# A change to a kernel

A Trainium2 kernel in raw Bass. Each change is traced through the code before it is run; then its result is given, and at the end why.

## The inputs

From the reference program:

~~~python
kernel_name = 'mk_conv_seq_d1_conv_nhwc192_r2_188ace'
~~~

The reference program's inputs, by name, type and shape:

~~~text
x: float32 [8, 64, 64, 96]
L0_conv_u_w: float32 [288, 96]
L0_conv_u_b: float32 [288]
L0_conv_v_w: float32 [288, 96]
L0_conv_v_b: float32 [288]
L0_conv_o_w: float32 [96, 288]
L0_conv_o_b: float32 [96]
L0_conv_rpe1_pos_w: float32 [256, 1]
L0_conv_rpe1_pos_b: float32 [256]
L0_conv_rpe1_lw: float32 [3, 256, 256]
L0_conv_rpe1_lb: float32 [3, 256]
L0_conv_rpe1_out_w: float32 [288, 256]
L0_conv_rpe1_out_b: float32 [288]
L0_conv_rpe2_pos_w: float32 [256, 1]
L0_conv_rpe2_pos_b: float32 [256]
L0_conv_rpe2_lw: float32 [3, 256, 256]
L0_conv_rpe2_lb: float32 [3, 256]
L0_conv_rpe2_out_w: float32 [288, 256]
L0_conv_rpe2_out_b: float32 [288]
~~~

## The kernel

This version passes the check below. Parts that the changes do not touch are left out, as marked.

~~~python
import itertools
import concourse.bass as bass
from concourse import mybir
from contextlib import ExitStack
IMAGES, HEIGHT, WIDTH, E = 8, 64, 64, 96
D = 288
RPE, LAYERS = 256, 3
EPS = 1e-8
P = 128
H = P // 2
NB = 4
STEPS = HEIGHT // 2
# ... lines 13 to 15 left out
NCH = 3
KW = (P, P, D - 2 * P)
REST = 3 * KW[2]
UNIT = 8
UNITS = D // UNIT
RC = RPE // P
TOK = NB * P
CH = 4
CHUNKS = STEPS // CH
# ... lines 25 to 28 left out
def tno_kernel(nc, x, x_eT, u_wT, u_b, v_wT, v_b, o_wT, o_b, pos_w, pos_b, lwT, lb, out_wT, out_b, out):
    f32, f32r, i32 = mybir.dt.float32, mybir.dt.float32r, mybir.dt.int32
    ALU, ACT, AX = mybir.AluOpType, mybir.ActivationFunctionType, mybir.AxisListType
    ctx = ExitStack()
    with ctx:
        base = -(-nc.sbuf_base // 32) * 32
        def place(name, shape, offset, dtype=f32):
            return nc.alloc_sbuf_tensor_at(name, shape, dtype, offset=base + offset)
        V_BYTES = STEPS * D * NB * 4
        v = place("v", [P, D // 2, STEPS * NB, 2], 0)
        free_rows = place("free_rows", [P, D // 2, 2, P], 0)
        def rows(first, count, width=P, partitions=slice(0, P)):
            return free_rows[partitions, first:first + count, 1, 0:width]
        CHUNK_ROWS = CH * NB
        FREE_CHUNKS = CHUNKS // 2
# ... lines 44 to 55 left out
        V = V_BYTES
        U_BYTES = D * NB * 4
        u_in = place("u_in", [P, CH, NB, D], V)
        x_e = place("x_e", [E, 2, TOK], V + 18432)
        x_e1 = place("x_e1", [E, CH, TOK], V + 18432)
        XHL = [22528, 32768]
        xh = [place(f"xh{k}", [KE, TOK], V + XHL[k], f32r) for k in range(2)]
        xl = [place(f"xl{k}", [KE, TOK], V + XHL[k] + 2048, f32r) for k in range(2)]
        xa = [place(f"xa{k}", [P, NB, E], V + (26624, 49152)[k]) for k in range(2)]
        u_out = place("u_out", [P, NB, D], V + 28160)
        g = place("g", [P, 5, TOK], V + 36864, f32r)
        g1 = [place(f"g1{k}", [P, 5, TOK], V + 26624 + 12288 * k, f32r) for k in range(2)]
        x_late = [place(f"x_late{k}", [P, CHUNK_ROWS, E], V + offset) for k, offset in enumerate((0, 13824, 36864))]
        def x_chunk(c):
            if c < FREE_CHUNKS:
                return rows(CHUNK_ROWS * c, CHUNK_ROWS, E)
            if c == FREE_CHUNKS:
                return free_rows[:, X_FREE:X_FREE + CHUNK_ROWS, 1, P - E:P]
            return x_late[c - FREE_CHUNKS - 1][:]
        x_n = place("x_n", [P, CH * NB, E], V + 22528)
        stage_place = [place(f"stage{k}", [P, 2, H, UNIT], V + U_BYTES * k) for k in range(CH)]
# ... lines 77 to 85 stand in the diff
        r_ones = place("r_ones", [P, P], V + 54528)
        r_posi = place("r_posi", [P, P], V + 55040, i32)
        wo_raw = place("wo_raw", [P, NCH, E], V + 20608)
        r_pw = place("r_pw", [P, 2, 2, RC], V + 20480)
        r_lb = place("r_lb", [P, 2, LAYERS, RC], V + 20512)
        K = V + 55552
        wv = place("wv", [KE, 2, D], K, f32r)
        wu = place("wu", [KE, 2, D], K + 2304, f32r)
        wo = place("wo", [P, 5, E], K + 4608, f32r)
        minus = place("minus", [P, 1], K + 6528)
        ident = place("ident", [P, P], K + 6560)
        swap = place("swap", [P, P], K + 7072)
        rn = place("rn", [P, ALL_STEPS * NB], K + 7584)
        n_tmp = place("n_tmp", [P, 3, CH * NB + 2], K + 8608)
# ... lines 100 to 103 left out
        X_BANK, O_BANK, Y_BANK = 6, 7, 4
# ... lines 105 to 109 left out
        u_dram = nc.dram_tensor("u_dram", (HALVES, STEPS, P, D * NB), f32, kind="Internal").ap()
        a_dram = nc.dram_tensor("a_dram", (2, UNITS, P, UNIT), f32, kind="Internal").ap()
        def sem(name):
            return ctx.enter_context(nc.semaphore(name))
        x_first_loaded, x_all_loaded = sem("x_first_loaded"), sem("x_all_loaded")
# ... lines 115 to 120 stand in the diff
        rpe_spread, rpe_normed, rpe_layer = sem("rpe_spread"), sem("rpe_normed"), sem("rpe_layer")
        a_ready, a_stored = sem("a_ready"), sem("a_stored")
        xn_loaded, squared, norms_summed, norms_ready = (
            sem("xn_loaded"), sem("squared"), sem("norms_summed"), sem("norms_ready"))
        xa_loaded = [sem(f"xa_loaded{k}") for k in range(2)]
        x_scaled, x_transposed, xh_ready, xl_ready = (
            sem("x_scaled"), sem("x_transposed"), sem("xh_ready"), sem("xl_ready"))
        projected, silu_done = sem("projected"), sem("silu_done")
        rows_set, g_rows_set = sem("rows_set"), sem("g_rows_set")
        ua_stored = [sem(f"ua_stored{k}") for k in range(2)]
        ub_stored = sem("ub_stored")
        u_loaded = [sem(f"u_loaded{k}") for k in range(CH)]
        ug_part, ug_ready, y_transposed = sem("ug_part"), sem("ug_ready"), sem("y_transposed")
        gh_ready, gl_ready = sem("gh_ready"), sem("gl_ready")
        o_projected, o_ready = sem("o_projected"), sem("o_ready")
        xe_loaded = [[sem(f"xe_loaded{h}{k}") for k in range((2, CH)[h])] for h in range(2)]
        o_stored = [[sem(f"o_stored{h}{k}") for k in range((2, CH)[h])] for h in range(2)]
        stage_loaded = [sem(f"stage_loaded{k}") for k in range(STAGES)]
        toepA_ready, toepB_ready = sem("toepA_ready"), sem("toepB_ready")
        vt_transposed, vt_ready = sem("vt_transposed"), sem("vt_ready")
        toep_zeroed = sem("toep_zeroed")
        columns_done, conv_done = sem("columns_done"), sem("conv_done")
# ... lines 143 to 149 stand in the diff
        def wait(engine, semaphore, count):
            if isinstance(count, int) and count <= 0:
                return
            engine.wait_ge(semaphore, count)
        def chunks(engine, body, alone=1, after=None, tail=2):
# ... lines 155 to 158 left out
            with engine.Fori(alone, CHUNKS - tail) as c:
                body(c, False, False)
            for c in range(CHUNKS - tail, CHUNKS):
                body(c, False, c == CHUNKS - 1)
        Y_PARTS, TILES = 3, 4
        def conv_through(engine, half, unit):
            before = half * (Y_PARTS * (UNITS - 1) + 1)
            if unit < UNITS - 1:
# ... lines 167 to 172 left out
        def _(sp):
            def rows_of(half, step, steps, i):
                j, first = step // (STEPS // 2), STEPS * half + 2 * (step % (STEPS // 2))
                return x[first:first + 2 * steps].rearrange("s (q c) (j i e) -> j i c (s q) e", q=2, j=2, i=2)[j, i]
            def tokens_of(array, half, step):
                j, first = step // (STEPS // 2), STEPS * half + 2 * (step % (STEPS // 2))
# ... lines 179 to 184 stand in the diff
                for i in range(2):
                    sp.dma_start(x_chunk(0)[H * i:H * i + H, NB * first:NB * (first + steps)],
                                 rows_of(0, first, steps, i)).then_inc(loaded, 16)
            for n, (weight, bias) in enumerate(((v_wT, v_b), (u_wT, u_b))):
                for array, partitions in ((weight, slice(0, E)), (bias, slice(E, KE))):
                    sp.dma_start(rows(W_RAW + NCH * n, NCH, E, partitions), array.rearrange("p (h q) -> p h q", h=NCH)
# ... lines 191 to 193 left out
            for n in range(2):
                for o in range(RC):
                    sp.dma_start(rows(lw_row(n, o, 0, 0), LAYERS * RC),
                                 lwT[n].rearrange("l (c p) (o q) -> o p (l c) q", p=P, q=P)[o]).then_inc(rpe_loaded, 16)
                for c in range(RC):
                    sp.dma_start(rows(OW + NCH * (RC * n + c), NCH, E),
                                 out_wT[n, P * c:P * c + P].rearrange("p (h q) -> p h q", h=NCH)).then_inc(rpe_loaded, 16)
                sp.dma_start(rows(OB + NCH * n, NCH, E, slice(0, 1)),
                             out_b[n:n + 1, :].rearrange("p (h q) -> p h q", h=NCH)).then_inc(rpe_loaded, 16)
# ... lines 203 to 208 left out
            def store_a(part):
                sp.wait_ge(a_ready, 2)
                units = slice(A_UNITS * part, A_UNITS * (part + 1))
                for n in range(2):
                    sp.dma_start(a_dram[n, units].rearrange("u k c -> k u c"),
                                 r_a[:, n].rearrange("p (u c) -> p u c", c=UNIT)[:, units]).then_inc(a_stored, 16)
            def load_norms(j):
                sp.wait_ge(norms_summed, 1 + CHUNKS + j)
                for i in range(2):
                    sp.dma_start(x_n[H * i:H * i + H], rows_of(1, CH * j, CH, i)).then_inc(xn_loaded, 16)
# ... lines 219 to 224 left out
            def store_u(half, t, source, stored):
                sp.wait_ge(silu_done, PAIRS * (STEPS * half + t) + PAIRS)
                sp.dma_start(u_dram[half, bass.ds(t, 1)].rearrange("s p m -> p (s m)"),
                             source.rearrange("p n c -> p (n c)")).then_inc(stored, 16)
# ... lines 229 to 237 left out
            def load_stage(half, n):
                k = n % STAGES
                if n >= STAGES:
                    sp.wait_ge(toepA_ready, UNITS * half + n - STAGES + 1)
                    sp.wait_ge(toepB_ready, 2 * (UNITS * half + n - STAGES + 1))
                src = a_dram[0, n]
                runs = bass.AP(src.tensor, src.offset, [[UNIT, H], [UNITS * P * UNIT, 2], [1, H * UNIT]])
                for i in range(2):
                    sp.dma_start(stage[half][k][H * i:H * i + H].rearrange("p a k c -> p a (k c)"), runs
                                 ).then_inc(stage_loaded[k], 16)
# ... lines 248 to 261 left out
            for c in range(CHUNKS):
                phase_a(c, c == 0, c == CHUNKS - 1)
            def phase_c(half):
                for n in range(STAGES, UNITS):
                    load_stage(half, n)
                    if half == 0 and n == NORMS_FROM + 1:
                        for k in range(2):
                            sp.wait_ge(ua_stored[k], 16 * (STEPS // 2))
# ... lines 270 to 272 left out
                    if half == 0 and n == UNITS - 2:
                        load_u(0, 2, 2)
                if half == 0:
                    sp.wait_ge(norms_summed, 1 + 2 * CHUNKS)
# ... lines 277 to 280 left out
                    load_u(1, 0, 0)
                for k in range(STAGES):
                    n = UNITS - STAGES + k
# ... lines 284 to 290 stand in the diff
                sp.wait_ge(x_transposed, STEPS + 1)
                load_xa(2, 2)
                def body(c, first, last):
                    for r in range(CH):
                        t = CH * c + r
                        if not (first and r == 0) and not (last and r > 0):
                            sp.wait_ge(y_transposed, NCH * t)
                            load_u(0, t + 3, r + 3)
# ... lines 299 to 313 stand in the diff
                for c in range(CHUNKS):
                    body(c, c == 0, c == CHUNKS - 1)
                store_out(0, STEPS - 1, STEPS - 1)
            def phase_b1():
                def body(c, first, last):
                    for r in range(CH):
                        t = CH * c + r
                        if not (first and r == 0) and not (last and r > 0):
                            sp.wait_ge(y_transposed, NCH * STEPS + NCH * t)
# ... lines 323 to 328 left out
                for c in range(CHUNKS):
                    body(c, c == 0, c == CHUNKS - 1)
# ... lines 331 to 341 left out
        def _(pool):
# ... lines 343 to 353 left out
            def scale(xs, source, r):
                factor = rn[:, bass.ds(xs * NB, NB)].unsqueeze(2).to_broadcast([P, NB, E])
                nc.gpsimd.tensor_tensor(out=xa[r % 2][:], in0=source, in1=factor, op=ALU.mult).then_inc(x_scaled, 1)
            def scale_a0(t, c, r):
                pool.wait_ge(norms_ready, 1 if isinstance(t, int) and t < FIRST else c + 2)
                wait(pool, x_transposed, t - 1)
                scale(t, x_chunk(c)[:, NB * r:NB * (r + 1)], r)
            def scale_a1(t, loads, chunk, r):
                pool.wait_ge(norms_ready, CHUNKS + chunk + 2)
                pool.wait_ge(xa_loaded[r % 2], 32 * loads)
                scale(STEPS + t, xa[r % 2][:], r)
            def square(source, target):
                nc.gpsimd.tensor_tensor(out=target, in0=source, in1=source, op=ALU.mult).then_inc(squared, 1)
            def square_a0(c, r):
                if r == 0:
                    pool.wait_ge(x_all_loaded, 32 * (c + 1))
                    pool.wait_ge(norms_summed, c + 1)
                square(x_chunk(c)[:, NB * r:NB * (r + 1)], x_sq[:, NB * r:NB * (r + 1)])
            def square_a1(j):
                pool.wait_ge(xn_loaded, 32 * (j + 1))
                square(x_n[:], x_n[:])
            def split_low(n, w):
                pool.wait_ge(w_split, n + 1)
                nc.gpsimd.tensor_tensor(out=w[:, 1].rearrange("p (h q) -> p h q", h=NCH),
                                        in0=rows(W_RAW + NCH * n, NCH, E, slice(0, KE)),
                                        in1=w[:, 0].rearrange("p (h q) -> p h q", h=NCH).bitcast(f32), op=ALU.subtract
                                        ).then_inc(w_lows, 1)
# ... lines 381 to 393 stand in the diff
                            square_a0(c + 2, k)
            for c in range(CHUNKS):
                phase_a(c, c == 0, c == CHUNKS - 1)
            def zero(tile, count):
                for k in range(2):
# ... lines 399 to 407 stand in the diff
                scale_a1(t, 1, 0, t)
            def gate(half, t, r, loads, start=0, end=D):
                pool.wait_ge(u_loaded[r % CH], 16 * CHUNKS * half + 16 * loads)
                tile = u_in[:, r % CH, :, start:end].rearrange("p n (c e) -> p n c e", e=2)
                return nc.gpsimd.tensor_tensor(
                    out=tile, in0=tile, in1=v[:, start // 2:end // 2, bass.ds(t * NB, NB)].rearrange("p c n e -> p n c e"),
                    op=ALU.mult)
            def open_b(half):
                conv_through(pool, half, EARLY // UNIT - 1)
                for t in range(1 + half):
                    gate(half, t, t, 1, 0, EARLY).then_inc(ug_part, 1)
                conv_through(pool, half, UNITS - 1)
# ... lines 420 to 423 left out
            def body0(c, first, last):
                for r in range(CH):
                    t = CH * c + r
                    if not (last and r == CH - 1):
                        gate(0, t + 1, r + 1, c + 1 + (r + 1) // CH).then_inc(ug_ready, 1)
                    if not (last and r >= CH - 2):
# ... lines 430 to 438 stand in the diff
                    if not (last and r == CH - 1) and not (first and r == 0):
                        gate(1, CH * c + (r + 1), r + 1, c + 1 + (r + 1) // CH).then_inc(ug_ready, 1)
            chunks(pool, body1)
        @block.scalar
        def _(act):
            act.dma_start(r_pw[:, 0], pos_w).then_inc(pos_loaded, 16)
            act.dma_start(r_pw[:, 1], pos_b).then_inc(pos_loaded, 16)
            def high_x(xs, r, bank=X_BANK):
                act.wait_ge(x_transposed, xs + 1)
                wait(act, projected, PAIRS * (xs - 1))
                nc.scalar.copy(xh[r % 2][0:E], ps[0:E, bank]).then_inc(xh_ready, 1)
            def silu(xs, pair, target, source):
                act.wait_ge(projected, PAIRS * xs + (pair + 1))
                nc.scalar.activation(target, source, ACT.Silu).then_inc(silu_done, 1)
# ... lines 453 to 455 left out
            def silu_v(half, t, pair):
                if half:
                    act.wait_ge(ug_ready, t + 1)
                silu(STEPS * half + t, pair, v[:, :, bass.ds(t * NB + 2 * pair, 2)],
# ... lines 460 to 463 left out
            def high_g(m, k, bank, tile, free):
                act.wait_ge(y_transposed, NCH * m + (k + 1))
                wait(act, o_projected, free)
                if k < 2:
                    nc.scalar.copy(tile[:, 2 * k], ps[:, bank]).then_inc(gh_ready, 1)
                else:
# ... lines 470 to 479 stand in the diff
                    t = CH * c + r
                    opening = first and r < FIRST
                    if not opening and not (last and r == CH - 1):
                        high_x(t + 1, r + 1)
                    for pair in range(2):
                        silu_v(0, t, pair)
                    if opening:
                        high_x(t + 1, r + 1)
                    for pair in range(2):
                        silu_u(0, t, pair, u_tile(0, r), ua_stored[r % 2], 16 * (2 * c + r // 2))
            for c in range(CHUNKS):
                phase_a(c, c == 0, c == CHUNKS - 1)
            def phase_c(half):
                def evacuate_vt(n):
                    N = UNITS * half + n
                    act.wait_ge(vt_transposed, N + 1)
                    wait(act, conv_done, N - 1)
                    nc.scalar.copy(vt[n % 2][:], ps[:, VT_BANK:VT_BANK + 2].rearrange("p b (c m) -> p (b c) m", m=P)
                                   ).then_inc(vt_ready, 1)
                def evacuate_y(n):
                    act.wait_ge(conv_done, UNITS * half + n + 1)
                    bank, pair, pairs = SET_BANK[n % 2], UNIT // 2 * n, UNIT // 4
                    nc.scalar.copy(v[:, pair:pair + pairs],
                                   ps[:, bank].rearrange("p (c e m) -> p c m e", e=2, m=P)).then_inc(conv_out, 1)
                    for i in range(2 if n < UNITS - 1 else 0):
                        to, of = slice(H * i, H * i + H), slice(H - H * i, P - H * i)
# ... lines 506 to 509 left out
                for n in range(UNITS):
                    if n:
                        evacuate_y(n - 1)
                    if n + 1 < UNITS:
                        evacuate_vt(n + 1)
                    elif half == 0:
                        high_x(STEPS, 0)
                evacuate_y(UNITS - 1)
            def body0(c, first, last):
                for r in range(CH):
                    t = CH * c + r
                    start = first and r == 0
                    if not start and not (last and r == CH - 1):
                        high_x(STEPS + t + 1, r + 1)
                    banks = [Y_BANK + (NCH * r + k) % 2 for k in range(NCH)]
# ... lines 525 to 530 stand in the diff
                        for pair in range(2):
                            silu_v(1, t, pair)
# ... lines 533 to 540 stand in the diff
                    for k in range(NCH):
                        high_g(STEPS + t, k, NCH * (r % 2) + k, g1[r % 2], 0 if first and r < 2 else STEPS + t - 1)
            phase_c(0)
            chunks(act, body0)
# ... lines 545 to 547 left out
        def _(dve):
            links = [0]
            def link(instruction):
                links[0] += 1
                instruction.then_inc(dve_chain, 1)
                dve.wait_ge(dve_chain, links[0])
            def inverse(total, root, inv):
                ts, stt = nc.vector.tensor_scalar, nc.vector.scalar_tensor_tensor
                steps = [lambda: ts(root.bitcast(i32), total.bitcast(i32), 1, None, ALU.logical_shift_right),
                         lambda: ts(root.bitcast(i32), root.bitcast(i32), float(ROOT_GUESS), None, ALU.add)]
                for _ in range(3):
                    steps += [lambda: nc.vector.reciprocal(inv, root),
                              lambda: stt(out=inv, in0=inv, scalar=0.5, in1=total, op0=ALU.mult, op1=ALU.mult),
                              lambda: stt(out=root, in0=root, scalar=0.5, in1=inv, op0=ALU.mult, op1=ALU.add)]
                return steps + [lambda: ts(root, root, EPS, None, ALU.add)]
            def set_x_rows(k):
                nc.vector.memset(xh[k][E:KE].bitcast(f32), 1.0).then_inc(rows_set, 1)
                nc.vector.memset(xl[k][E:KE].bitcast(f32), 0.0).then_inc(rows_set, 1)
            for k in range(2):
                set_x_rows(k)
            def norms(first_step, steps, batch, layer=None):
                cols = steps * NB
                wide = cols if layer is None else cols + 2
                total, root, inv = (n_tmp[:, k, 0:wide] for k in range(3))
                small = [lambda: nc.vector.tensor_scalar(total[:, 0:cols], total[:, 0:cols], 1.0 / E, None, ALU.mult)]
                small += inverse(total, root, inv)
                small += [lambda: nc.vector.reciprocal(rn[:, bass.ds(first_step * NB, cols)], root[:, 0:cols])]
                links = len(small) - 1
                def piece(k):
                    if k == 0:
                        dve.wait_ge(norms_summed, batch + 1)
                        if layer is not None:
                            dve.wait_ge(rpe_summed, layer + 1)
                            nc.vector.tensor_scalar(total[:, cols:wide], ps[:, R_BANK, 0:2 * P:P], 1.0 / RPE, None, ALU.mult)
                    else:
                        dve.wait_ge(norm_chain, links * batch + k)
                    small[k]().then_inc(norm_chain if k < links else norms_ready, 1)
                    if k == links and layer is not None:
                        link(nc.vector.reciprocal(inv[:, cols:wide], root[:, cols:wide]))
                        for n in range(2):
                            nc.vector.tensor_scalar(r_diag[:, n], ident[:], inv[:, cols + n:cols + n + 1], None,
                                                    ALU.mult).then_inc(rpe_diag, 1)
                return [lambda k=k: piece(k) for k in range(len(small))]
            def sum_squares(steps, x2, batch, squares):
# ... lines 592 to 600 stand in the diff
                return norms(STEPS + CH * j, CH, 1 + CHUNKS + j)
            def run(pieces):
                for piece in pieces:
                    piece()
            def rpe_square():
                nc.vector.tensor_tensor(out=rows(RSQ, 2 * RC), in0=rows(RH, 2 * RC), in1=rows(RH, 2 * RC), op=ALU.mult
                                        ).then_inc(rpe_squared, 1)
            def rpe_norm(layer):
                dve.wait_ge(rpe_spread, layer + 1)
                for c in range(RC):
                    nc.vector.scalar_tensor_tensor(out=r_in[:, :, c], in0=r_h[:, :, c], scalar=0.0,
                                                   in1=ps[:, R_BANK, 0:2 * P].rearrange("p (n k) -> p n k", n=2),
                                                   op0=ALU.max, op1=ALU.mult).then_inc(rpe_normed, 1)
            def rpe_finish(layer):
# ... lines 615 to 622 left out
                link(last)
                rpe_square()
            def rpe_out(n):
                dve.wait_ge(rpe_layer, LAYERS + 1 + n)
                nc.vector.tensor_copy(r_a[:, n], ps[:, R_BANK, 0:D]).then_inc(a_ready, 1)
            def low_x(xs, r, bank=X_BANK):
# ... lines 629 to 639 stand in the diff
                for c in range(RC):
                    last = nc.vector.tensor_scalar(r_h[:, n, c], r_pos[:], r_pw[:, 0, n, c:c + 1],
                                                   r_pw[:, 1, n, c:c + 1], ALU.mult, ALU.add)
# ... lines 643 to 674 stand in the diff
                        else:
                            rpe_out(0)
                    if isinstance(c, int) and c == LAYERS + 1 and r == 0:
                        rpe_out(1)
                    if r == 3 and not (isinstance(c, int) and c >= CHUNKS - 2):
                        sum_a0(c + 2)
            chunks(dve, phase_a, LAYERS + 2)
            def split_wo():
                w, bias = KW[2], slice(REST, REST + 2)
                dve.wait_ge(wo_loaded, 6 * 16)
                nc.vector.tensor_copy(wo[:, 0:4:2], wo_raw[:, 0:2]).then_inc(wo_split, 1)
                nc.vector.tensor_copy(wo[0:REST + 2, 4], wo_raw[0:REST + 2, 2]).then_inc(wo_split, 1)
                nc.vector.tensor_scalar(minus[bias], ident[bias, REST + 1:REST + 2], -1.0, None, ALU.mult
                                        ).then_inc(wo_split, 1)
                dve.wait_ge(wo_split, 3)
                nc.vector.tensor_tensor(out=wo[:, 1:4:2], in0=wo_raw[:, 0:2], in1=wo[:, 0:4:2].bitcast(f32),
                                        op=ALU.subtract).then_inc(wo_split, 1)
                nc.vector.tensor_tensor(out=wo[2 * w:REST, 4], in0=wo_raw[2 * w:REST, 2],
                                        in1=wo[2 * w:REST, 4].bitcast(f32), op=ALU.subtract).then_inc(wo_split, 1)
                nc.vector.scalar_tensor_tensor(out=wo[bias, 4], in0=wo[bias, 4].bitcast(f32), scalar=minus[bias],
                                               in1=wo_raw[bias, 2], op0=ALU.mult, op1=ALU.add).then_inc(wo_split, 1)
            split_wo()
            def phase_c(half):
                def toeplitz(axis, n):
                    N = UNITS * half + n
                    dve.wait_ge(stage_loaded[n % STAGES], 32 * ((UNITS // STAGES) * half + n // STAGES + 1))
                    if axis == 0:
                        nc.vector.tensor_copy(
                            toepA[n % 2][:], stage[half][n % STAGES][:, axis].rearrange("p k c -> p c k")[:, :, ::-1]
                        ).then_inc(toepA_ready, 1)
                        return
# ... lines 706 to 712 stand in the diff
                if half:
                    add_x(0, STEPS - 1, STEPS - 1, 16 * (STEPS // 2))
                dve.wait_ge(projected, PAIRS * STEPS * (half + 1))
                toeplitz(1, 0)
                toeplitz(0, 1)
# ... lines 718 to 724 stand in the diff
                        dve.wait_ge(columns_done, TILES * (UNITS * half + n + 1))
                        toeplitz(0, n + 2)
                    if half == 0 and n % 4 == 0 and n >= NORMS_FROM:
# ... lines 728 to 739 stand in the diff
                for i in range(2):
                    to, of = slice(H * i, H * i + H), slice(H - H * i, P - H * i)
                    nc.vector.tensor_copy(v[to, UNIT // 2 * n + UNIT // 4:UNIT // 2 * (n + 1)],
                                          ps[of, SET_BANK[n % 2] + 1].rearrange("p (c e m) -> p c m e", e=2, m=P)
                                          ).then_inc(conv_crossed, 1)
            def set_rows(half, tiles):
                for tile in tiles:
                    nc.vector.memset(tile[REST:REST + 2, 4].bitcast(f32), 1.0).then_inc(g_rows_set, 1)
            def low_g(m, k, bank, tile):
                dve.wait_ge(gh_ready, (NCH + 1) * m + (k + 1 if k < 2 else k + 2))
# ... lines 750 to 754 left out
            def add_x(half, t, r, loads):
# ... lines 756 to 760 left out
                nc.vector.tensor_tensor(out=tile, in0=ps[0:E, bank], in1=tile, op=ALU.add).then_inc(o_ready, 1)
            def body0(c, first, last):
                for r in range(CH):
                    t = CH * c + r
                    start = first and r == 0
# ... lines 766 to 778 stand in the diff
                    if not first or r >= 2:
                        add_x(1, t - 2, r + 2, 16 * c + (16 if r >= 2 else 0))
                    for k in range(NCH):
                        low_g(STEPS + t, k, NCH * (r % 2) + k, g1[r % 2])
            phase_c(0)
            set_rows(0, [g])
            set_x_rows(1)
# ... lines 786 to 789 left out
            for t in range(STEPS - 2, STEPS):
                add_x(1, t, t, 16 * CHUNKS)
        @block.tensor
        def _(pe):
# ... lines 794 to 826 left out
            def transpose_x(xs, r, bank=X_BANK):
                pe.wait_ge(x_scaled, xs + 1)
                wait(pe, xl_ready, xs)
                for n in range(NB):
                    last = nc.tensor.transpose(ps[0:E, bank, n * P:(n + 1) * P], xa[r % 2][:, n], ident[:])
                last.then_inc(x_transposed, 1)
            def project(half, xs, r, pair):
                pe.wait_ge(xl_ready, xs + 1)
                wait(pe, silu_done, PAIRS * xs + pair + 1 - (A_SETS if half == 0 else 2))
# ... lines 836 to 842 left out
            def transpose_g(half, t, r, k, bank, free, early=False):
                m = STEPS * half + t
                if early:
                    pe.wait_ge(ug_part, half + 1)
                else:
                    pe.wait_ge(ug_ready, m + 1)
                wait(pe, gl_ready, free)
                columns = ps[0:KW[k], bank].rearrange("p (s i q c) -> p s q i c", s=2, i=2, q=2)
                for n in range(NB):
                    last = nc.tensor.transpose(columns[:, n // 2, n % 2], u_in[:, r % CH, n, k * P:k * P + KW[k]], ident[:])
                last.then_inc(y_transposed, 1)
            def project_out(m, tile, bank, free, which=range(NCH)):
                for k in which:
                    if k == 0:
                        wait(pe, o_ready, free)
                    pe.wait_ge(gl_ready, NCH * m + (k + 1))
# ... lines 859 to 886 left out
            def phase_a(c, first, last):
                for r in range(CH):
                    t = CH * c + r
                    opening = first and r < FIRST
# ... lines 891 to 904 left out
            def phase_c(half):
                def transpose_v(n):
                    N = UNITS * half + n
                    wait(pe, vt_ready, N)
                    for c in range(UNIT):
                        last = nc.tensor.transpose(ps[:, VT_BANK + c // NB, (c % NB) * P:(c % NB + 1) * P],
                                                   v[:, UNIT // 2 * n + c // 2, :, c % 2], (ident, swap)[c // NB][:])
                    last.then_inc(vt_transposed, 1)
                def along_columns(n):
                    N = UNITS * half + n
# ... lines 915 to 917 left out
                    for c in range(NB):
                        for i, o, b in ((0, 0, 0), (1, 1, 0), (0, 1, 1), (1, 0, 1)):
                            of, to, ch = slice(H * i, H * i + H), slice(H * o, H * o + H), NB * b + c
                            last = nc.tensor.matmul(ps[to, SET_BANK[n % 2] + b, c * P:(c + 1) * P],
                                                    toepA[n % 2][of, ch], v[of, UNIT // 2 * n + ch // 2, :, ch % 2],
                                                    start=(c == 0), stop=False, skip_group_check=True)
                            if c == NB - 1:
                                last.then_inc(columns_done, 1)
                def along_rows(n):
                    N = UNITS * half + n
                    if n < 2:
                        pe.wait_ge(toep_zeroed, 4 * half + 2 * n + 2)
                    pe.wait_ge(vt_ready, N + 1)
# ... lines 931 to 937 stand in the diff
                transpose_v(0)
                for n in range(UNITS):
                    if n < 2:
                        pe.wait_ge(silu_done, PAIRS * STEPS * (half + 1) - 1 + n)
                    along_columns(n)
                    if n + 1 < UNITS:
# ... lines 944 to 947 left out
            def body0(c, first, last):
                for r in range(CH):
                    t = CH * c + r
                    xs = STEPS + t
                    start = first and r == 0
                    banks = [Y_BANK + (NCH * r + k) % 2 for k in range(NCH)]
                    if start:
                        pe.wait_ge(rows_set, 6)
# ... lines 956 to 965 stand in the diff
                        for pair in range(2):
                            project(1, xs, r, pair)
                    transpose_g(0, t, r, 2, banks[2], NCH * t + 1)
                    project(1, xs, r, 2)
                    if start:
                        pe.wait_ge(g_rows_set, 1)
                        pe.wait_ge(wo_split, 6)
# ... lines 973 to 980 stand in the diff
                    start = first and r == 0
                    if start:
                        conv_through(pe, 1, UNITS - 2)
                    for k in range(NCH):
                        if start and k == 2:
                            conv_through(pe, 1, UNITS - 1)
                        transpose_g(1, t, r, k, NCH * (r % 2) + k, 0 if first and r < 2 else NCH * (STEPS - 2) + NCH * t + (k + 1), start and k < 2)
# ... lines 988 to 1026 left out
~~~

## The check

Each version is built for the chip and then run in the instruction-level simulator with its race detector on. The run must end, and the outputs must be finite and agree with the reference within bounds. A version can fail by a data race, a semaphore race, a deadlock, NaN or inf, wrong values, a read of memory that it has not written, or a refusal by the build. The simulator fills memory that was never written with NaN and refuses most reads of bytes that still belong to an earlier tile.

## Change 1, to the kernel above

~~~diff
--- before.py
+++ after.py
@@ -77,9 +77,11 @@
         STAGE_PLACES = ((0, 1, 3), (1, 2, 3))
         stage = [[stage_place[k] for k in places] for places in STAGE_PLACES]
         toepA = [place(f"toepA{k}", [P, UNIT, H], V + (50688, 52736)[k]) for k in range(2)]
-        toepB = [place(f"toepB{k}", [P, UNIT, P], V + (32768, 28672)[k]) for k in range(2)]
+        toepB0, toepB1, toepB2 = (place(f"toepB{k}", [P, UNIT, P], V + (32768, 18432, 28672)[k]) for k in range(3))
+        toepB = ((toepB0, toepB1), (toepB0, toepB2))
         vt = [place(f"vt{k}", [P, UNIT, P], V + (36864, 45056)[k]) for k in range(2)]
         x_sq = place("x_sq", [P, CH * NB, E], V + 43008)
+        x_sq1 = place("x_sq1", [P, CH * NB, E], V)
         r_a = place("r_a", [P, 2, D], V + 50688)
         r_diag = place("r_diag", [P, 2, P], V + 52992)
         r_pos = place("r_pos", [P, P], V + 54016)
@@ -115,6 +117,7 @@
         weights_loaded, wo_loaded, wo_split = sem("weights_loaded"), sem("wo_loaded"), sem("wo_split")
         w_split, w_lows = sem("w_split"), sem("w_lows")
         pos_loaded, rpe_loaded = sem("pos_loaded"), sem("rpe_loaded")
+        opening_squared = sem("opening_squared")
         zeroed, consts_ready, positions = sem("zeroed"), sem("consts_ready"), sem("positions")
         dve_chain, norm_chain = sem("dve_chain"), sem("norm_chain")
         rpe_squared, rpe_summed, rpe_diag = sem("rpe_squared"), sem("rpe_summed"), sem("rpe_diag")
@@ -143,7 +146,7 @@
         conv_out, conv_crossed = sem("conv_out"), sem("conv_crossed")
         FIRST = 2
         NORMS_FROM = 4
-        WARM = (12, 34, 8)
+        WARM = (12, 22, 8)
         A_UNITS = 4
         A_PARTS = UNITS // A_UNITS
         RPE_LOADS = 1 + 2 * (RC + RC + 1)
@@ -179,6 +182,8 @@
                 return array[first:first + 2].rearrange("s e (j m) -> j e s m", j=2)[j]
             def load_x_all(c):
                 wait(sp, x_all_loaded, 32 * c)
+                if c == FREE_CHUNKS + 1:
+                    sp.wait_ge(norms_summed, 3)
                 for i in range(2):
                     sp.dma_start(x_chunk(c)[H * i:H * i + H], rows_of(0, CH * c, CH, i)).then_inc(x_all_loaded, 16)
             for first, steps, loaded in ((0, FIRST, x_first_loaded), (FIRST, CH - FIRST, x_all_loaded)):
@@ -284,7 +289,7 @@
                     sp.wait_ge(toepA_ready, UNITS * half + n + 1)
                     sp.wait_ge(toepB_ready, 2 * (UNITS * half + n + 1))
                     load_u(half, STAGE_PLACES[half][k], STAGE_PLACES[half][k])
-                sp.wait_ge(columns_done, TILES * (UNITS * half + UNITS))
+                sp.wait_ge(conv_done, UNITS * half + UNITS)
                 for k in range((2, CH)[half]):
                     load_xe(half, k, k)
             def phase_b0():
@@ -299,15 +304,15 @@
                         if t + 3 < STEPS:
                             sp.wait_ge(x_transposed, STEPS + t + 2)
                             load_xa(t + 3, r + 1)
+                        if t >= STEPS - 2:
+                            sp.wait_ge(y_transposed, NCH * t)
+                            load_stage(1, t - (STEPS - 2))
                         if not first or r >= 2:
                             sp.wait_ge(o_stored[0][r % 2], 32 * c + 16 * (r // 2))
                             load_xe(0, t, r)
                         if not (first and r == 0):
                             store_out(0, t - 1, r + 1)
                         if t == STEPS - 1:
-                            sp.wait_ge(y_transposed, NCH * t)
-                            for n in range(2):
-                                load_stage(1, n)
                             sp.wait_ge(y_transposed, NCH * (t + 1))
                             load_stage(1, 2)
                         store_u(1, t, u_out, ub_stored)
@@ -381,13 +386,9 @@
             for t, (n, w) in enumerate(((0, wv), (1, wu))):
                 scale_a0(t, 0, t)
                 split_low(n, w)
-            for r in range(FIRST, CH):
-                scale_a0(r, 0, r)
-                for k in range(2 * (r - FIRST), 2 * (r - FIRST) + 2):
-                    square_a0(1, k)
             def phase_a(c, first, last):
                 for r in range(CH):
-                    if not first:
+                    if not (first and r < FIRST):
                         scale_a0(CH * c + r, c, r)
                     if c < CHUNKS - 2:
                         for k in (((), (), (0,), (1, 2, 3)) if first else ((), (0,), (1,), (2, 3)))[r]:
@@ -399,9 +400,9 @@
                     nc.gpsimd.memset(tile[H * k:H * k + H, :, H - H * k:P - H * k], 0.0).then_inc(toep_zeroed, 1)
                     pool.wait_ge(toep_zeroed, count + k + 1)
             pool.wait_ge(projected, PAIRS * STEPS)
-            zero(toepB[0], 0)
-            pool.wait_ge(ua_stored[1], 16 * (STEPS // 2))
-            zero(toepB[1], 2)
+            zero(toepB[0][0], 0)
+            pool.wait_ge(wo_split, 6)
+            zero(toepB[0][1], 2)
             for j in range(CHUNKS):
                 square_a1(j)
             for t in range(2):
@@ -430,9 +431,9 @@
                         scale_a1(t + 2, 2 * c + (r // 2 + 2), c + (r + 2) // CH, r)
             chunks(pool, body0)
             pool.wait_ge(projected, 2 * PAIRS * STEPS)
-            zero(toepB[0], 4)
+            zero(toepB[1][0], 4)
             pool.wait_ge(ub_stored, 16 * STEPS)
-            zero(toepB[1], 6)
+            zero(toepB[1][1], 6)
             open_b(1)
             def body1(c, first, last):
                 for r in range(CH):
@@ -470,10 +471,16 @@
                     w = KW[2]
                     nc.scalar.copy(tile[0:w, 4], ps[0:w, bank]).then_inc(gh_ready, 1)
                     nc.scalar.copy(tile[2 * w:3 * w, 4], ps[0:w, bank]).then_inc(gh_ready, 1)
+            def squares_of(source, target, chunk):
+                act.wait_ge(x_all_loaded, 32 * (chunk + 1))
+                nc.scalar.activation(target, source, ACT.Square).then_inc(opening_squared, 1)
+            late = slice(NB * FIRST, NB * CH)
+            squares_of(x_chunk(0)[:, late], x_sq[:, late], 0)
             act.wait_ge(weights_loaded, 4 * 16)
             for n, w in enumerate((wv, wu)):
                 nc.scalar.copy(w[:, 0].rearrange("p (h q) -> p h q", h=NCH), rows(W_RAW + NCH * n, NCH, E, slice(0, KE))
                                ).then_inc(w_split, 1)
+            squares_of(x_chunk(1), x_sq1[:], 1)
             high_x(0, 0)
             def phase_a(c, first, last):
                 for r in range(CH):
@@ -525,6 +532,7 @@
                     if start:
                         for pair in range(2):
                             silu_v(1, t, pair)
+                        high_x(STEPS + 1, 1)
                     for k in range(2):
                         high_g(t, k, banks[k], g, t)
                     if not start:
@@ -533,8 +541,6 @@
                     high_g(t, 2, banks[2], g, t)
                     for pair in range(2):
                         silu_u(1, t, pair, u_out, ub_stored, 16 * t)
-                    if start:
-                        high_x(STEPS + 1, 1)
             def body1(c, first, last):
                 for r in range(CH):
                     t = CH * c + r
@@ -592,9 +598,9 @@
                 dve.wait_ge(squared, squares)
                 nc.vector.reduce_sum(n_tmp[:, 0, 0:steps * NB], x2, axis=AX.X).then_inc(norms_summed, 1)
             def sum_a0(c):
-                sum_squares(CH, x_sq[:], c + 1, CH * c)
+                sum_squares(CH, x_sq[:], c + 1, CH * (c - 1))
             def sum_a1(j):
-                sum_squares(CH, x_n[:], 1 + CHUNKS + j, CH * (CHUNKS - 1) + j + 1)
+                sum_squares(CH, x_n[:], 1 + CHUNKS + j, CH * (CHUNKS - 2) + j + 1)
             def norms_a0(c, layer=None):
                 return norms(CH * c, CH, c + 1, layer)
             def norms_a1(j):
@@ -629,11 +635,8 @@
                 dve.wait_ge(xh_ready, xs + 1)
                 nc.vector.tensor_tensor(out=xl[r % 2][0:E], in0=ps[0:E, bank], in1=xh[r % 2][0:E].bitcast(f32),
                                         op=ALU.subtract).then_inc(xl_ready, 1)
-            def squares_of(first, steps):
-                tiles = slice(NB * first, NB * (first + steps))
-                link(nc.vector.tensor_tensor(out=x_sq[:, tiles], in0=x_chunk(0)[:, tiles], in1=x_chunk(0)[:, tiles],
-                                             op=ALU.mult))
-                nc.vector.reduce_sum(n_tmp[:, 0, 0:steps * NB], x_sq[:, tiles], axis=AX.X).then_inc(norms_summed, 1)
+            def sum_opening(first, steps, squares):
+                nc.vector.reduce_sum(n_tmp[:, 0, 0:steps * NB], squares, axis=AX.X).then_inc(norms_summed, 1)
             dve.wait_ge(pos_loaded, 2 * 16)
             dve.wait_ge(positions, 2)
             for n in range(2):
@@ -643,32 +646,34 @@
             link(last)
             rpe_square()
             dve.wait_ge(x_first_loaded, 32)
-            squares_of(0, FIRST)
+            early = slice(0, NB * FIRST)
+            link(nc.vector.tensor_tensor(out=x_sq[:, early], in0=x_chunk(0)[:, early], in1=x_chunk(0)[:, early],
+                                         op=ALU.mult))
+            sum_opening(0, FIRST, x_sq[:, early])
             run(norms(0, FIRST, 0))
-            dve.wait_ge(x_all_loaded, 32)
-            dve.wait_ge(x_scaled, 1)
-            squares_of(FIRST, CH - FIRST)
+            dve.wait_ge(opening_squared, 1)
+            sum_opening(FIRST, CH - FIRST, x_sq[:, NB * FIRST:NB * CH])
+            opening = norms(FIRST, CH - FIRST, 1, 0)
+            run(opening[:6])
             low_x(0, 0)
-            opening = norms(FIRST, CH - FIRST, 1, 0)
-            run(opening[:9])
+            run(opening[6:])
+            dve.wait_ge(opening_squared, 2)
+            sum_opening(CH, CH, x_sq1[:])
             low_x(1, 1)
-            run(opening[9:])
             def phase_a(c, first, last):
                 networks = isinstance(c, int) and c <= LAYERS
                 for r in range(CH):
                     if not (last and r == CH - 1) and not (first and r == 0):
                         low_x(CH * c + (r + 1), r + 1)
-                    if first and r == 1:
-                        sum_a0(1)
                     if r == 0 and not last:
                         pieces = norms_a0(c + 1, c if networks and not first else None)
-                    if r < 2 and not last and not first:
+                    if r < 2 and not last:
                         half_way = len(pieces) // 2
+                        if first:
+                            half_way = (len(pieces), 0)[r]
                         run(pieces[half_way * r:half_way * (r + 1)])
                     if networks and r == 2:
                         rpe_norm(c)
-                    if first and r == 2:
-                        run(pieces)
                     if networks and r == 3:
                         if c < LAYERS:
                             rpe_finish(c)
@@ -706,7 +711,7 @@
                     for k in range(2):
                         rows = slice(H * k, H * k + H)
                         nc.vector.tensor_copy(
-                            toepB[n % 2][rows, :, rows],
+                            toepB[half][n % 2][rows, :, rows],
                             stage[half][n % STAGES][rows, axis].rearrange("p k c -> p c k")[:, :, ::-1]
                         ).then_inc(toepB_ready, 1)
                 toeplitz(0, 0)
@@ -718,7 +723,7 @@
                 if half:
                     dve.wait_ge(ub_stored, 16 * STEPS)
                 else:
-                    dve.wait_ge(ua_stored[1], 16 * (STEPS // 2))
+                    dve.wait_ge(wo_split, 6)
                 toeplitz(1, 1)
                 for n in range(UNITS):
                     if n + 2 < UNITS:
@@ -728,12 +733,13 @@
                         sum_a1((n - NORMS_FROM) // 4)
                         pieces = iter(norms_a1((n - NORMS_FROM) // 4))
                     if half == 0 and n >= NORMS_FROM:
-                        run(itertools.islice(pieces, 4))
+                        run(itertools.islice(pieces, 5))
+                    if half == 0 and n == UNITS - 1:
+                        set_x_rows(0)
                     if n + 2 < UNITS:
                         dve.wait_ge(conv_done, UNITS * half + n + 1)
                         toeplitz(1, n + 2)
                 if half == 0:
-                    set_x_rows(0)
                     low_x(STEPS, 0)
                 dve.wait_ge(conv_done, UNITS * (half + 1))
                 n = UNITS - 1
@@ -766,13 +772,13 @@
                     if not start and not (last and r == CH - 1):
                         low_x(STEPS + t + 1, r + 1)
                     banks = [Y_BANK + (NCH * r + k) % 2 for k in range(NCH)]
+                    if start:
+                        low_x(STEPS + 1, 1)
                     low_g(t, 0, banks[0], g)
                     low_g(t, 1, banks[1], g)
                     if not start:
                         add_x(0, t - 1, r + 1, 32 * c + 16 * ((r - 1) // 2) + 16)
                     low_g(t, 2, banks[2], g)
-                    if start:
-                        low_x(STEPS + 1, 1)
             def body1(c, first, last):
                 for r in range(CH):
                     t = CH * c + r
@@ -931,7 +937,7 @@
                     pe.wait_ge(toepB_ready, 2 * (N + 1))
                     for c in range(UNIT):
                         last = nc.tensor.matmul(ps[:, SET_BANK[n % 2] + c // NB, (c % NB) * P:(c % NB + 1) * P],
-                                                vt[n % 2][:, c], toepB[n % 2][:, c],
+                                                vt[n % 2][:, c], toepB[half][n % 2][:, c],
                                                 start=False, stop=True, skip_group_check=True)
                     last.then_inc(conv_done, 1)
                 pe.wait_ge(silu_done, PAIRS * STEPS * (half + 1) - 2)
@@ -956,10 +962,11 @@
                         for pair in range(2):
                             conv_through(pe, 0, UNITS - 2 + pair)
                             project(1, xs, r, pair)
+                        transpose_x(xs + 1, 1)
                     elif not (last and r == CH - 1):
                         transpose_x(xs + 1, r + 1)
                     for k in range(2):
-                        transpose_g(0, t, r, k, banks[k], 0 if start else NCH * t + (k - 1))
+                        transpose_g(0, t, r, k, banks[k], 0 if start else NCH * t + (k - 1), start)
                     if not start:
                         if first and r == 1:
                             pe.wait_ge(rows_set, 8)
@@ -973,8 +980,6 @@
                     project_out(t, g, O_BANK, t, range(2))
                     project(1, xs, r, 3)
                     project_out(t, g, O_BANK, t, (2,))
-                    if start:
-                        transpose_x(xs + 1, 1)
             def body1(c, first, last):
                 for r in range(CH):
                     t = CH * c + r
~~~

### Trace

1. The hunks in order:
 - toepB becomes three buffers: 32768, 18432 and 28672 past V, with pairs (0,1) for half 0 and (0,2) for half 1. x_sq1 is placed at V+0. opening_squared is new. WARM[1] goes from 34 to 22.
 - SP: load_x_all(5) gains `norms_summed, 3`. The wait before load_xe becomes conv_done. load_stage(1,0) and (1,1) move to t=30 and t=31.
 - Pool: the opening scales of steps 2 and 3 move into phase_a, and the chunk 1 squares go. The zeroing waits on wo_split.
 - ACT: two Square activations are added. high_x(33) moves up.
 - DVE: opening sums, square counts, piece order, toepB waits, islice 5, and set_x_rows(0) and low_x(33) placed earlier.
 - PE: toepB index, transpose_x(33) earlier, early=True for k<2 of the first step.

2. Space for x_sq1. It holds 16*96*4 = 6144 bytes, V+0..6144, exactly x_late[0], which is chunk 5 (FREE_CHUNKS = 4). Could the chunk 5 load land on squares still being read? norms_summed is 1 after steps 0-1, 2 after steps 2-3, and 3 after `sum_opening(CH, CH, x_sq1[:])`. The new wait asks for 3, the completion of that read. The load's call site and lines 44 to 55 are left out.

3. opening_squared. ACT squares chunk 0's late rows (wait 32 on x_all_loaded), then chunk 1 (wait 64). load_x_all(1) waits for 32 before it issues, so two chunks never share a partial count. Square is an ordinary ScalarE function, with both operands in SBUF. DVE waits 1, then 2. The late rows written by ACT and the early rows written by DVE in x_sq are disjoint.

4. Pool square counts. In chunk 0 phase_a squares chunk 2: k=0 at r=2 and k=1,2,3 at r=3, four increments. sum_a0(2) waits CH*(2-1) = 4, and sum_a0(7) waits 24. Six chunks give 24, and sum_a1(0) waits 25. square_a0(2,0) waits norms_summed 3, by which time both reads of x_sq are complete. norms_summed after chunk 7 is 9, which is 1+CHUNKS.

5. DVE norm order. `small` has 1+12+1 = 14 pieces, so links = 13. Batches 0, 1, 2 run one after another: opening[:6], low_x(0,0), opening[6:], then the chunk 1 sum. In phase_a, first r=0 runs pieces[0:14], since half_way = 14. At r=1 half_way = 0 and the slice is empty. Each piece runs once. scale_a0(2) needs norms_ready 2 and x_transposed 1; scale_a0(4) needs norms_ready 3.

6. Can the opening deadlock? opening[0] waits rpe_summed 1 ahead of low_x(0,0), where it used to come after. PE's transpose_x(1) waits xl_ready 1. A cycle would close if PE put the first rpe sum behind transpose_x(1). That part of PE is left out. The rpe square is issued by DVE well before, so nothing printed forms a cycle. On ACT, weights and chunk 1 are both SP loads independent of DVE. Pool's scales of steps 0 and 1 need norms_ready 1 only, and its w_split waits come before ACT's chunk 1 Square. low_x(1,1) needs high_x(1), hence transpose_x(1) and project of step 0, both after low_x(0,0). No loop appears.

7. toepB1 at 18432..22528. It covers wo_raw (20608..21760), r_pw, r_lb, part of x_late[1] (up to 19968) and x_e. Pool waits projected 32*PAIRS and wo_split 6. The former covers all scaling of chunk 6; Pool did its squares itself; the latter covers every wo_raw reader. DVE has its own projected wait and wo_split 6. x_e is loaded only after conv_done 36, so along_rows(35) has read the buffer. x_n begins at 22528 and touches only its end address. PE's toep_zeroed counts 2, 4, 6, 8 still match.

8. u_out (28160..32768), apart from the first 512 bytes that x_n shares, is written next by silu_u(1,0), whose ub_stored wait is 0. Is the old store still reading? SP waits both ua_stored counts at n=5 in phase_c(0). Later it issues load_u(0,2,2) and the rest; ACT's silu_v(1,0) waits ug_ready 1, behind u_loaded. The exact position of `load_u(0,0)` is left out, but it is likely behind that wait.

9. Early high_x(33). xh1/xl1 occupy 32768..36864, the whole of toepB0. The last half 0 reader is unit 34. PE runs conv_through for units 34 and 35 before transpose_x(33), and high_x waits x_transposed 34. DVE's low_x(33) follows xh_ready 34. X_BANK is free because transpose_x(33) waits xl_ready 33. The order on PE (project 0, 1, transpose 33), ACT (silu, high_x 33, high_g) and DVE (low_x 33, low_g) agrees. transpose_g k=2 waits gl_ready 1, which is reachable.

10. early=True in half 0. open_b(0) increments ug_part once after the gate of columns 0..EARLY for t=0; PE waits 1. Half 1 already uses k<2 under the same EARLY, so 256 columns are covered. The later gate of the rest touches other columns. Banks 4 and 5 are safe because PE itself has passed conv_through 35.

11. Stage loads. For half 1 places are slots 1, 2, 3. At t=30 the wait is y_transposed 90, so step 29 (slot 1) is consumed. At t=31 it is 93, so step 30 (slot 2) is consumed. Slot 3 waits for 96. The last load_u, at t=28, fills slot 3. Does blocking SP before load_xe(30) and store_out(29) stall PE? Step 29's transposes need xe of step 28 and ub_stored 16*29 at most, both issued in earlier trips. Step 30's need xe 29 and stores through 29 at most. No cycle.

12. set_x_rows(0) at n=35 writes partition 96 at 22528..26624, inside x_n. The last sum_a1 is at n=32, and its pieces (5+5+4) end at n=34. rows_set becomes 6 as PE expects.

13. Weighing. No printed line fails. The riskiest access is high_x(33) over toepB0, closed by conv_through before transpose_x(33). The residual doubt is PE's hidden opening order against rpe_summed, and the unseen tenants of V+0. The forecast is a pass.

Verdict before the run: it passes the check (chance of passing: 80 in 100).

### Result

The version passed the check. It also gave the right result on a Trainium2 chip.

## Why change 1 passed

A near version failed with a data race:

~~~text
RaceCondition: Single-core race (core 0)
WRITE(toepB1_75) without proper synchronization with prior op READ(wo_raw_86) which is DVE instruction #222, but this WRITE is only synchronized with DVE instructions through #221.
Prior Instruction I-3685 : DVE TensorTensor wait:S[wo_split]>=3 out=[dt.float32r@wo_91_set+96:[[480, 128], [192, 2], [1, 96]]] in=[dt.float32@wo_raw_86_set:[[288, 128], [1, 192]], dt.float32@wo_91_set:[[480, 128], [192, 2], [1, 96]]] op=AluOpType.subtract  update:S[wo_split]++1
[cut]
~~~

From that version to this one:

~~~diff
--- before.py
+++ after.py
@@ -723,4 +723,6 @@
                 if half:
                     dve.wait_ge(ub_stored, 16 * STEPS)
+                else:
+                    dve.wait_ge(wo_split, 6)
                 toeplitz(1, 1)
                 for n in range(UNITS):
~~~

The tightest new overlap is `toepB1`, placed at V+18432 and 4096 bytes long, so it ends at V+22528. It covers all of `wo_raw`, which runs from V+20608 to V+21760. Before the change the second toepB buffer lay at V+28672, clear of `wo_raw`, and waited on `ua_stored[1]`.

Two engines write `toepB1` in half 0: Pool zeroes the off-diagonal blocks, and DVE copies in the diagonal ones. Each has its own `wait_ge(wo_split, 6)`. `split_wo` makes exactly six increments, one per instruction, so 6 means every read of `wo_raw` has completed.

The near version lacked only the DVE wait. Its message names a READ of `wo_raw` by DVE #222, the subtract that waits `wo_split` 3, and a WRITE of `toepB1` synchronized with DVE only through #221. The writer's engine is not named; it is likely the copy in `toeplitz(1, 1)`, since Pool's wait is in both versions.

The deciding rule comes from the message together with the repair, which adds one DVE wait: a DVE write over bytes that DVE read earlier needs a wait or an explicit drain, and queue order does not count. The Trainium skill's VectorE page measures a same-engine read-after-write hazard, not this write-after-read. The near version's effect on a chip is not run.

The trace in hindsight. One statement is false: step 8 says that the exact position of `load_u(0, 0)` is left out. It is printed: `load_u(half, STAGE_PLACES[half][k], STAGE_PLACES[half][k])` issues it with half 0 and k = 0, after the loop over n and so after the `ua_stored` waits at n = 5. The conclusion of step 8 stands, and on firmer ground. Step 7 decided the case: it laid `toepB1` over `wo_raw` (20608..21760) and closed it with "DVE has its own projected wait and wo_split 6". Step 13 ranked `high_x(33)` as the riskier access, while the near version broke at step 7's.

In step 7, "Pool did its squares itself" is a weak ground; the chunk's scaling needs `norms_ready`, hence the finished squares.

Steps 2 and 6 left the load's call site and PE's opening order open. Step 10 inferred `EARLY` and rested on `VT_BANK` and the waits in `conv_through`, all unprinted. The pass settles these doubts for the checker, and the chip run gave the right result.

To carry over. When a buffer is moved onto new bytes, list every engine that writes it and every earlier reader of those bytes, and check that each writer waits for those reads to complete, also where reader and writer are both on DVE.
